# A change to a kernel

A Trainium2 kernel in raw Bass. Each change is traced through the code before it is run; then its result is given, and at the end why.

## The inputs

From the reference program:

~~~python
kernel_name = 'mk_perceiver_d1_seqx_r2_0e7c76'
~~~

The reference program's inputs, by name, type and shape:

~~~text
x: float32 [8, 128, 512]
ctx_1024: float32 [8, 2048, 512]
L0_xattn_wq: float32 [512, 512]
L0_xattn_wk: float32 [512, 512]
L0_xattn_wv: float32 [512, 512]
L0_xattn_wo: float32 [512, 512]
L0_xattn_rel_bias: float32 [32, 16]
L0_attn_ln1_w: float32 [512]
L0_attn_ln2_w: float32 [512]
L0_attn_Wq: float32 [512, 512]
L0_attn_Wk: float32 [512, 512]
L0_attn_Wv: float32 [512, 512]
L0_attn_Wg: float32 [512, 512]
L0_attn_Wo: float32 [512, 512]
L0_attn_gamma: float32 [16]
L0_attn_gn_w: float32 [512]
L0_attn_gn_b: float32 [512]
L0_attn_gate_w: float32 [1408, 512]
L0_attn_up_w: float32 [1408, 512]
L0_attn_down_w: float32 [512, 1408]
L0_ffn_w_router: float32 [512, 8]
L0_ffn_b_router: float32 [8]
L0_ffn_w1: float32 [8, 512, 2048]
L0_ffn_b1: float32 [8, 2048]
L0_ffn_w2: float32 [8, 2048, 512]
L0_ffn_b2: float32 [8, 512]
~~~

## The kernel

This version passes the check below. Parts that the changes do not touch are left out, as marked.

~~~python
from contextlib import ExitStack
import concourse.bass as bass
from concourse import mybir
F32 = mybir.dt.float32
F32R = mybir.dt.float32r
I32 = mybir.dt.int32
U32 = mybir.dt.uint32
ALU = mybir.AluOpType
ACT = mybir.ActivationFunctionType
AX = mybir.AxisListType
P = 128
B, T, D = 8, 128, 512
# ... lines 13 to 18 left out
C = SRC // CS
# ... lines 20 to 24 left out
E = 8
F = 2048
FT = F // P
Q = FT // 4
MT = B * T // P + E
RING_BANKS = 5
# ... lines 31 to 51 left out
def ring_plan():
    place, user, last, count = {}, {}, {}, 0
    for t in range(STEPS):
# ... lines 55 to 57 left out
        for kind, n in turn:
            if 0 <= n < LAST_T:
                for j in range(HG):
                    at = count % RING_BANKS
                    place[kind, HG * n + j] = at
                    user[kind, HG * n + j] = last.get(at, ("none", 0))
                    last[at] = (kind, HG * n + j)
# ... lines 65 to 73 left out
def attention_phase(nc, env):
    bank = env["bank"]
    ring, misc, kv_bank, o_bank = bank[0:RING_BANKS], bank[5], bank[6], bank[7]
    ident = env["ident"]
    with ExitStack() as ctx:
        def sb(name, shape, dt=F32):
            return ctx.enter_context(nc.sbuf_tensor(name, shape, dt))
        def sem(name):
            return ctx.enter_context(nc.semaphore(name))
        w_hi, w_lo, h_hi, h_lo = env["w_hi"], env["w_lo"], env["h_hi"], env["h_lo"]
        x_res, z, ln1 = env["x_res"], env["z"], env["ln1_sb"]
        r_mv, r_small, r_eps = env["r_mv"], env["r_small"], env["r_eps"]
        wkv_hi, wkv_lo = [w[:].rearrange("p s c n -> p (s c) n") for w in (w_hi, w_lo)]
        ctx_hi, ctx_lo = [h[:].rearrange("p c b t -> p (c b t)").rearrange("p (u c s) -> p u c s", u=2, c=DC)
                          for h in (h_hi, h_lo)]
# ... lines 89 to 92 left out
        bias = x_res[:, 0:4].rearrange("p b d -> p (b d)").rearrange("p (u j w) -> p u j w", u=2, j=HG)
        shift0 = x_res[:, 4:8].rearrange("p b d -> p (b d)").rearrange("p (u j s t) -> p u j s t", u=2, j=HG, s=2)
# ... lines 95 to 117 left out
        normed, turned, copied = sem("normed"), sem("turned"), sem("copied")
# ... lines 119 to 143 left out
        with nc.Block() as block:
            @block.sync
            def _(sp):
# ... lines 147 to 168 left out
                def load_shift0(i):
                    if i < 2:
                        sp.wait_ge(q_mm, B)
                    else:
                        last = (i - 2) // G * C * G + (i - 2) % G
                        sp.wait_ge(shifted, HG * (last + 1))
# ... lines 175 to 184 left out
                sp.dma_start(ident[:], env["ident_in"][:]).then_inc(ident_in, 16)
# ... lines 186 to 197 left out
                for t in range(STEPS):
# ... lines 199 to 222 left out
                    if t == BIAS_FREE:
                        sp.wait_ge(biased, HG * G * B)
                        sp.wait_ge(x_stored, 16 * (1 + B // 2))
                        sp.dma_start(x_res[:, 0:B // 2], env["x_dram"].rearrange("b t d -> t b d")[:, 0:B // 2]
# ... lines 227 to 230 left out
                    if t == SHIFT0_FREE:
                        sp.wait_ge(shifted, HG * (LAST_U + G))
                        sp.wait_ge(x_stored, 16 * B)
                        sp.dma_start(x_res[:, B // 2:B - 1], env["x_dram"].rearrange("b t d -> t b d")[:, B // 2:B - 1]
                                     ).then_inc(res_in[1], 16)
            @block.gpsimd
            def _(pool):
                def low_part(n, i):
                    pool.wait_ge(ctx_hi_done, n * DC + i + 1)
                    pool.tensor_tensor(ctx_lo[:, n % 2, i, :], raw[:, i % 2] if n else ctx0[:, i],
                                       ctx_hi[:, n % 2, i, :].bitcast(F32), ALU.subtract).then_inc(ctx_lo_done, 1)
                def first_shift(i):
                    pool.wait_ge(shift0_in[i % 2], 16 * (i // 2 + 1))
                    pool.wait_ge(shift_out, i + 1)
                    for s in range(2):
                        pool.tensor_tensor(shift0[:, i % 2, :, s, :], shift0[:, i % 2, :, s, :], shift[:, i % G],
                                           ALU.add).then_inc(shift0_done, 1)
                def add_up(u):
# ... lines 249 to 252 left out
                    if c == 0:
                        if b:
                            pool.wait_ge(total_mm, (b - 1) * G + g + 1)
                        pool.tensor_tensor(total[:, g], parts[0], parts[1], ALU.add).then_inc(add_step, 1)
                        parts = parts[2:]
                    for i, part in enumerate(parts):
                        pool.wait_ge(add_step, adds_done(u) - len(parts) + i)
                        pool.tensor_tensor(total[:, g], total[:, g], part, ALU.add).then_inc(add_step, 1)
# ... lines 261 to 274 left out
            def _(act):
                def high_part(n, i):
# ... lines 277 to 282 left out
                    act.activation(ctx_hi[:, n % 2, i, :], raw[:, i % 2] if n else ctx0[:, i], ACT.Copy
                                   ).then_inc(ctx_hi_done, 1)
                def keep_k(t):
# ... lines 286 to 291 left out
                    act.activation(k[:, n % C, g, :], kv_bank[:], ACT.Copy).then_inc(kv_out, 1)
                def keep_v(t):
# ... lines 294 to 297 left out
                    act.activation(v[:, n % (C + 1), g, :], (o_bank if t < LAG else kv_bank)[:], ACT.Copy
# ... lines 299 to 303 left out
                def keep_query(b):
                    act.wait_ge(q_mm, b + 1)
                    act.activation(q_home[b], misc[:].rearrange("p (g t) -> p g t", g=G), ACT.Copy).then_inc(q_done, 1)
                def high_weights(i):
                    act.wait_ge(wv_in if i else wk_in, 16)
                    for c in range(i * DC, (i + 1) * DC):
                        act.activation(wkv_hi[:, c, :], w_raw[:, c, :], ACT.Copy).then_inc(w_hi_done, 1)
                def keep_shift(i):
# ... lines 312 to 315 left out
                    act.activation(shift[:, g], misc[:].rearrange("p (j t) -> p j t", j=HG), ACT.Copy
# ... lines 317 to 323 left out
                def high_h(b):
                    act.wait_ge(turned, B + b + 1)
                    for c in range(DC):
                        cp = act.activation(h_hi[:, c, b, :], ring[b % RING_BANKS][:, c * T:(c + 1) * T], ACT.Copy,
# ... lines 328 to 333 left out
                for t in range(STEPS):
# ... lines 335 to 351 left out
                    if 0 <= t - RK_STEP < DC:
                        act.wait_ge(rk_in, 16)
                        act.wait_ge(kv_mm, 2 * LAST_T)
                        act.activation(w_hi[:, 0, t - RK_STEP, :], rk_raw[:, t - RK_STEP, :], ACT.Copy
# ... lines 356 to 362 left out
            def _(dve):
                def shift_scores(u):
# ... lines 365 to 373 left out
                    for j in range(HG):
# ... lines 375 to 377 left out
                        if c == 0:
                            i0 = 2
                            dve.tensor_tensor(pT[:, u % 2, j, 0:2], sc[:, 0:2], shift0[:, g % 2, j], ALU.add)
                        dve.tensor_tensor(pT[:, u % 2, j, i0:], sc[:, i0:],
                                          shift[:, g, j].unsqueeze(1).broadcast_to([P, ST - i0, T]), ALU.add
                                          ).then_inc(shifted, 1)
                def maxima(a):
                    m, g = divmod(a, G)
                    b, c = divmod(m, C)
                    for j in range(HG):
# ... lines 388 to 390 left out
                        if c == 0:
# ... lines 392 to 394 left out
                            dve.tensor_tensor(sc[:, 0:BW], sc[:, 0:BW], bias[:, i % 2, j, :], ALU.add
# ... lines 396 to 408 left out
                def divide(b):
                    dve.wait_ge(o_mm, (b + 1) * C * G)
                    dve.wait_ge(rinv_done, (b + 1) * G)
                    dve.tensor_tensor(aT[:], o_bank[:].rearrange("p (g t) -> p g t", g=G), aT[:], ALU.mult
                                      ).then_inc(o_done, 1)
                def residual(b):
                    dve.wait_ge(wo_mm, b + 1)
                    dve.wait_ge(x_in, 16 * (b + 1))
                    dve.tensor_tensor(x_row[:] if b < B - 1 else x_res[:, b, :], misc[:], x_row[:], ALU.add
                                      ).then_inc(x_done, 1)
                def moment(b):
# ... lines 420 to 423 left out
                    dve.bn_stats(stats[:, b, :], x_res[:, b, :]).then_inc(moments, 1)
                    dve.wait_ge(moments, MOMENT_AT[b])
                    dve.bn_aggr(r_mv[:, b, :], stats[:, b, :]).then_inc(moments, 1)
                def scales(part, first):
# ... lines 428 to 431 left out
                    dve.tensor_tensor(r_small[:, 4, part], r_small[:, 1, part], r_small[:, 1, part], ALU.mult
                                      ).then_inc(moments, 1)
                    dve.wait_ge(moments, n + 2)
                    dve.tensor_tensor(r_small[:, 2, part], r_small[:, 4, part], r_mv[:, part, 1], ALU.mult
                                      ).then_inc(moments, 1)
                def scales_end(part, first):
# ... lines 438 to 441 left out
                    dve.tensor_tensor(r_small[:, 6, part], r_small[:, 1, part], r_small[:, 5, part], ALU.mult
                                      ).then_inc(moments, 1)
                    dve.wait_ge(moments, n + 5)
                def normalise(b):
                    dve.tensor_scalar(normal[:, b, :], x_res[:, b, :], r_mv[:, b, 0:1], r_small[:, 6, b:b + 1],
                                      ALU.subtract, ALU.mult).then_inc(normed, 1)
                def low_h(b):
                    dve.wait_ge(h_hi_done, b + 1)
                    for c in range(DC):
                        lo = dve.scalar_tensor_tensor(out=h_lo[:, c, b, :], in0=ring[b % RING_BANKS][:, c * T:(c + 1) * T],
                                                      scalar=ln1[:, c:c + 1], in1=h_hi[:, c, b, :].bitcast(F32),
                                                      op0=ALU.mult, op1=ALU.subtract)
                    lo.then_inc(h_lo_done, 1)
                def low_weights(i):
                    for c in range(i * DC, (i + 1) * DC):
                        dve.wait_ge(w_hi_done, c + 1)
                        dve.tensor_tensor(wkv_lo[:, c, :], w_raw[:, c, :], wkv_hi[:, c, :].bitcast(F32), ALU.subtract
# ... lines 459 to 473 left out
                dve.tensor_scalar(table, misc[0:H, 0:BL], eps[0:H, 1:2], None, ALU.subtract).then_inc(table_done, 1)
# ... lines 475 to 477 left out
                for b in range(B):
                    dve.tensor_scalar(xs[:, b, :], xs[:, b, :], mv[:, b, 0:1], std[:, 1, b:b + 1], ALU.subtract, ALU.mult
                                      ).then_inc(normed, 1)
                for b in range(B):
                    dve.wait_ge(turned, b + 1)
                    dve.tensor_copy(xT[b // 4][:, b % 4], ring[b % RING_BANKS][:].rearrange("p (c t) -> p c t", c=DC)
                                    ).then_inc(copied, 1)
                for t in range(STEPS):
# ... lines 486 to 501 left out
                    if 0 <= t - RK_STEP - 1 < DC:
                        c = t - RK_STEP - 1
                        dve.wait_ge(w_hi_done, 2 * DC + c + 1)
                        dve.tensor_tensor(w_lo[:, 0, c, :], rk_raw[:, c, :], w_hi[:, 0, c, :].bitcast(F32), ALU.subtract
# ... lines 506 to 530 left out
            def _(pe):
# ... lines 532 to 559 left out
                def scores(a):
# ... lines 561 to 567 left out
                    if a == 0:
                        pe.wait_ge(copied, B)
# ... lines 570 to 612 left out
                def spread(i):
# ... lines 614 to 621 left out
                    for j in range(HG):
                        h = HG * g + j
                        mm = pe.transpose(misc[:, j * T:(j + 1) * T], mneg[:, h:h + 1].broadcast_to([P, P]), ident[:])
# ... lines 625 to 638 left out
                def turn_x():
                    pe.wait_ge(ident_in, 32)
                    for b in range(B):
                        pe.wait_ge(normed, b + 1)
                        if b >= RING_BANKS:
                            pe.wait_ge(copied, b - RING_BANKS + 1)
                        for c in range(DC):
                            mm = pe.transpose(ring[b % RING_BANKS][:, c * T:(c + 1) * T], xs[:, b, c * P:(c + 1) * P],
                                              ident[:])
                        mm.then_inc(turned, 1)
                def turn_h(b):
# ... lines 650 to 654 left out
                    for c in range(DC):
                        mm = pe.transpose(ring[b % RING_BANKS][:, c * T:(c + 1) * T], normal[:, b, c * P:(c + 1) * P],
                                          ident[:])
                    mm.then_inc(turned, 1)
                def query(b):
# ... lines 660 to 664 left out
                    pe.wait_ge(copied, b + 1)
# ... lines 666 to 710 left out
def retention_phase(nc, env):
    bank, ident, x_res, z = env["bank"], env["ident"], env["x_res"], env["z"]
# ... lines 713 to 715 left out
    SLOT = {name: i % 2 for i, (name, _) in enumerate(WEIGHTS)}
    NTH = {name: i for i, (name, _) in enumerate(WEIGHTS)}
    with ExitStack() as ctx:
        def sb(name, shape, dt=F32):
            return ctx.enter_context(nc.sbuf_tensor(name, shape, dt))
        def sem(name):
            return ctx.enter_context(nc.semaphore(name))
        h_hi, h_lo, w_hi, w_lo = env["h_hi"], env["h_lo"], env["w_hi"], env["w_lo"]
# ... lines 724 to 744 left out
        v_step = sem("r_v_step")
# ... lines 746 to 748 left out
        s_mm, p_done, y_mm, y_out = sem("r_s_mm"), sem("r_p_done"), sem("r_y_mm"), sem("r_y_out")
# ... lines 750 to 752 left out
        y_hi_done, y_lo_done = sem("r_y_hi"), sem("r_y_lo")
# ... lines 754 to 759 left out
        with nc.Block() as block:
            @block.sync
            def _(sp):
                for i, (name, src) in enumerate(WEIGHTS):
# ... lines 764 to 769 left out
            def _(pool):
                pool.dma_start(ahead[:], env["ahead_in"]).then_inc(c_in, 16)
                pool.dma_start(causal[:], env["causal_in"]).then_inc(c_in, 16)
                pool.dma_start(gam[:], env["gamma"].unsqueeze(0).broadcast_to([P, H])).then_inc(c_in, 16)
# ... lines 774 to 777 left out
            def _(act):
                def weights(name):
# ... lines 780 to 782 left out
                    for c in range(DC):
                        act.activation(w_hi[:, SLOT[name], c, :], w_raw[:, SLOT[name], c, :], ACT.Copy
                                       ).then_inc(w_hi_done, 1)
                weights("rq")
                act.wait_ge(v_step, 1)
# ... lines 788 to 790 left out
                act.wait_ge(v_step, 3)
# ... lines 792 to 795 left out
                for b in range(B):
# ... lines 797 to 802 left out
                    act.activation(yT[:, :, b, :], bank[6 + b % 2][:].rearrange("p (g t) -> p g t", g=G), ACT.Copy
                                   ).then_inc(y_out, 1)
# ... lines 805 to 810 left out
                for b in range(B):
                    act.wait_ge(gated, b + 1)
                    act.activation(h_hi[:, :, b, :], yT[:, :, b, :], ACT.Copy).then_inc(y_hi_done, 1)
# ... lines 814 to 820 left out
            def _(dve):
                count = [0]
                def step(ins):
                    count[0] += 1
                    ins.then_inc(v_step, 1)
                    dve.wait_ge(v_step, count[0])
                def weights(name):
                    for c in range(DC):
                        dve.wait_ge(w_hi_done, (NTH[name] - 1) * DC + c + 1)
                        dve.tensor_tensor(w_lo[:, SLOT[name], c, :], w_raw[:, SLOT[name], c, :],
                                          w_hi[:, SLOT[name], c, :].bitcast(F32), ALU.subtract).then_inc(w_lo_done, 1)
# ... lines 832 to 840 left out
                def decays():
                    dve.wait_ge(c_in, 96)
                    dve.tensor_scalar(gtmp[:, 0, :], gam[:], 0.0, None, ALU.min)
                    step(dve.scalar_tensor_tensor(out=gtmp[:, 1, :], in0=gam[:], scalar=-1.0, in1=gam[:], op0=ALU.mult,
                                                  op1=ALU.max))
                    dve.wait_ge(a_step, 2)
                    step(dve.tensor_tensor(gtmp[:, 1, :], gtmp[:, 0, :], gtmp[:, 3, :], ALU.subtract))
                    for h in range(H):
                        st = dve.tensor_scalar(decay[:, h, :], ahead[:], gtmp[:, 1, h:h + 1], None, ALU.mult)
                    step(st)
                for n, job in enumerate(jobs):
# ... lines 852 to 860 left out
                    if LAST_JOB["rk"] + 1 <= n < LAST_JOB["rk"] + 1 + B:
                        b = n - LAST_JOB["rk"] - 1
                        dve.tensor_scalar(z[:, b, :], x_res[:, b, :], mv[:, b, 0:1], small[:, 1, b:b + 1],
                                          ALU.subtract, ALU.mult)
                weights("ro")
                dve.wait_ge(a_step, 3)
                step(dve.tensor_tensor(decay[:], decay[:], causal[:].unsqueeze(1).broadcast_to([P, H, T]),
                                       ALU.mult))
                def weigh(b):
# ... lines 870 to 872 left out
                    for j in range(HG):
                        dve.tensor_tensor(pT[:, b % 2, j], bank[j][:].rearrange("p (g t) -> p g t", g=G),
                                          decay_of[:, j], ALU.mult).then_inc(p_done, 1)
                def pair_stats(b):
                    dve.wait_ge(y_out, b + 1)
# ... lines 878 to 891 left out
                step(dve.tensor_tensor(rows[:, 0, :], pmv[:, :, 0], bank[0][:, 0:G * B], ALU.subtract))
                step(dve.tensor_tensor(rows[:, 1, :], rows[:, 0, :], rows[:, 0, :], ALU.mult))
                step(dve.tensor_tensor(rows[:, 6, :], rows[:, 1, :], pmv[:, :, 1], ALU.add))
                moment = count[0]
                dve.wait_ge(a_step, 4)
                step(dve.reciprocal(rows[:, 3, :], rows[:, 2, :]))
                step(dve.tensor_tensor(rows[:, 4, :].rearrange("p (b g) -> p b g", g=G),
                                       rows[:, 3, :].rearrange("p (b g) -> p b g", g=G),
                                       gnw[:].unsqueeze(1).broadcast_to([P, B, G]), ALU.mult))
                step(dve.tensor_tensor(rows[:, 0, :], rows[:, 4, :], bank[0][:, 0:G * B], ALU.mult))
                step(dve.tensor_tensor(rows[:, 5, :].rearrange("p (b g) -> p b g", g=G),
                                       gnb[:].unsqueeze(1).broadcast_to([P, B, G]),
                                       rows[:, 0, :].rearrange("p (b g) -> p b g", g=G), ALU.subtract))
                assert moment == MOMENT, moment
                dve.wait_ge(gate_done, B)
                def gate(b):
                    for g in range(G):
                        m = b * G + g
                        sc = dve.tensor_scalar(yT[:, g, b, :], yT[:, g, b, :], rows[:, 4, m:m + 1],
                                               rows[:, 5, m:m + 1], ALU.mult, ALU.add)
                    sc.then_inc(scaled, 1)
                    dve.wait_ge(scaled, b + 1)
                    dve.tensor_tensor(yT[:, :, b, :], yT[:, :, b, :], gT[:, :, b, :], ALU.mult).then_inc(gated, 1)
                def gate_lo(b):
                    dve.wait_ge(y_hi_done, b + 1)
                    dve.tensor_tensor(h_lo[:, :, b, :], yT[:, :, b, :], h_hi[:, :, b, :].bitcast(F32), ALU.subtract
                                      ).then_inc(y_lo_done, 1)
                def keep(b):
                    dve.wait_ge(o_mm, b + 1)
                    dve.tensor_tensor(z[:, b, :], bank[2 + b % 2][:], z[:, b, :], ALU.add).then_inc(o_out, 1)
                    dve.wait_ge(o_out, b + 1)
                    dve.tensor_tensor(x_res[:, b, :], x_res[:, b, :], z[:, b, :], ALU.add)
# ... lines 924 to 932 left out
            def _(pe):
                def project(n, name, g, f):
# ... lines 935 to 941 left out
                    for i, (hs, ws) in enumerate(((h_hi, w_hi), (h_hi, w_lo), (h_lo, w_hi))):
# ... lines 943 to 959 left out
                def mix(b):
                    pe.wait_ge(p_done, (b + 1) * HG)
                    if b >= 2:
                        pe.wait_ge(y_out, b - 1)
# ... lines 964 to 969 left out
                for n, job in enumerate(jobs):
# ... lines 971 to 978 left out
                pe.wait_ge(v_step, MOMENT)
                pe.matmul(bank[1][:, 0:G * B], blk[:], rows[:, 6, :], start=True, stop=True).then_inc(var_mm, 1)
                for b in range(B):
                    pe.wait_ge(y_lo_done, b + 1)
                    if b >= 2:
                        pe.wait_ge(o_out, b - 1)
                    for i, (ys, ws) in enumerate(((h_hi, w_hi), (h_hi, w_lo), (h_lo, w_hi))):
# ... lines 986 to 989 left out
def glu_phase(nc, env):
    bank, ident, x_res, z = env["bank"], env["ident"], env["x_res"], env["z"]
# ... lines 992 to 996 left out
    with ExitStack() as ctx:
        def sb(name, shape, dt=F32):
            return ctx.enter_context(nc.sbuf_tensor(name, shape, dt))
        def sem(name):
            return ctx.enter_context(nc.semaphore(name))
# ... lines 1002 to 1033 left out
        normed, flipped, copied, logit_mm = sem("f_normed"), sem("f_turned"), sem("f_copied"), sem("f_logit_mm")
        with nc.Block() as block:
            @block.sync
            def _(sp):
                sp.dma_start(ln2[:], env["ln2"]).then_inc(ln2_in, 16)
                sp.dma_start(wr[:], env["w_router"].rearrange("(c p) e -> p c e", p=P)).then_inc(ln2_in, 16)
                for k, (i0, i1) in enumerate(PIECES):
                    for j, name in enumerate(("gate", "up")):
# ... lines 1042 to 1053 left out
                for n, at, size in ROUTE_INPUTS:
                    rows = env[n] if n == "before_in" else env[n].unsqueeze(0).broadcast_to([P, size])
                    sp.dma_start(arena[:, at:at + size], rows).then_inc(env["route_in"], 16)
# ... lines 1057 to 1063 left out
            def _(act):
                def weights(n):
                    i = n % IT
                    if n < IT:
                        for k, piece in enumerate(PIECES):
# ... lines 1069 to 1072 left out
                    for j in range(2):
                        cp = act.activation(gu_hi[:, n % 2, j], raw[:, j, :, i * P:(i + 1) * P], ACT.Copy)
                    cp.then_inc(gu_hi_done, 1)
                def tokens(half):
# ... lines 1077 to 1079 left out
                    for b in range(half * HALF, (half + 1) * HALF):
                        act.wait_ge(turned, b + 1)
                        for c in range(DC):
                            cp = act.activation(hT_hi[:, c, b % HALF * T:(b % HALF + 1) * T],
                                                bank[b % 2][:, c * T:(c + 1) * T], ACT.Copy, scale=ln2[:, c:c + 1])
# ... lines 1085 to 1088 left out
                for half in range(2):
# ... lines 1090 to 1094 left out
                    for i in range(IT):
# ... lines 1096 to 1104 left out
                        if half == 0:
                            act.wait_ge(down_in[i % RING], (i // RING + 1) * 16)
                            act.activation(down_hi[:, i, :], down[:, i % RING, :], ACT.Copy).then_inc(down_hi_done, 1)
                        act.wait_ge(prod_done, n + 1)
                        act.activation(aT_hi[:, i, :], prod[:, n % 2, :], ACT.Copy).then_inc(a_hi_done, 1)
# ... lines 1110 to 1112 left out
            def _(dve):
# ... lines 1114 to 1116 left out
                for b in range(B):
                    dve.tensor_scalar(z[:, b, :], z[:, b, :], scale[:, b:b + 1], None, ALU.mult).then_inc(scaled, 1)
                def weights(n):
                    i = n % IT
                    dve.wait_ge(gu_hi_done, n + 1)
                    for j in range(2):
                        sub = dve.tensor_tensor(gu_lo[:, n % 2, j], raw[:, j, :, i * P:(i + 1) * P],
                                                gu_hi[:, n % 2, j].bitcast(F32), ALU.subtract)
                    sub.then_inc(gu_lo_done, 1)
                def tokens(b):
                    dve.wait_ge(h_hi_done, b + 1)
                    for c in range(DC):
                        cols = slice(b % HALF * T, (b % HALF + 1) * T)
                        sub = dve.scalar_tensor_tensor(out=hT_lo[:, c, cols], in0=bank[b % 2][:, c * T:(c + 1) * T],
                                                       scalar=ln2[:, c:c + 1], in1=hT_hi[:, c, cols].bitcast(F32),
                                                       op0=ALU.mult, op1=ALU.subtract)
                    sub.then_inc(h_lo_done, 1)
                def narrowed(b):
                    dve.wait_ge(down_mm, b + 1)
                    dve.tensor_tensor(x_res[:, b, :], bank[6 + b % 2][:], x_res[:, b, :], ALU.add).then_inc(down_out, 1)
                def moment(b):
                    dve.wait_ge(down_out, b + 1)
                    dve.bn_stats(stats[:, b, :], x_res[:, b, :]).then_inc(moment_step, 1)
# ... lines 1140 to 1146 left out
                def normal(b):
                    dve.tensor_scalar(z[:, b, :], x_res[:, b, :], mv[:, b, 0:1], small[:, 1, b:b + 1],
                                      ALU.subtract, ALU.mult).then_inc(normed, 1)
                def keep_turned(b):
# ... lines 1151 to 1153 left out
                    dve.tensor_copy(xnT, bank[0][:].rearrange("p (c t) -> p c t", c=DC)).then_inc(copied, 1)
                for half in range(2):
# ... lines 1156 to 1167 left out
                    for i in range(IT):
# ... lines 1169 to 1181 left out
                        if half == 0:
                            dve.wait_ge(down_hi_done, i + 1)
                            dve.tensor_tensor(down_lo[:, i, :], down[:, i % RING, :], down_hi[:, i, :].bitcast(F32),
                                              ALU.subtract).then_inc(down_lo_done, 1)
                        dve.wait_ge(silu_done, n + 1)
                        dve.tensor_tensor(prod[:, n % 2, :], bank[4 + n % 2][:], prod[:, n % 2, :], ALU.mult
                                          ).then_inc(prod_done, 1)
                        dve.wait_ge(a_hi_done, n + 1)
                        dve.tensor_tensor(aT_lo[:, i, :], prod[:, n % 2, :], aT_hi[:, i, :].bitcast(F32),
                                          ALU.subtract).then_inc(a_lo_done, 1)
# ... lines 1192 to 1198 left out
            def _(pe):
                def turn(b):
# ... lines 1201 to 1203 left out
                    for c in range(DC):
                        mm = pe.transpose(bank[b % 2][:, c * T:(c + 1) * T], z[:, b, c * P:(c + 1) * P], ident[:])
                    mm.then_inc(turned, 1)
                def narrow(b):
# ... lines 1208 to 1210 left out
                    for i in range(IT):
# ... lines 1212 to 1218 left out
                        for k, (a, w) in enumerate(((aT_hi, down_hi[:]), (aT_lo, down_hi[:]), (aT_hi, down_lo[:]))):
# ... lines 1220 to 1222 left out
                def flip(b):
                    pe.wait_ge(normed, b + 1)
                    if b:
                        pe.wait_ge(copied, b)
                    for c in range(DC):
                        mm = pe.transpose(bank[0][:, c * T:(c + 1) * T], z[:, b, c * P:(c + 1) * P], ident[:])
                    mm.then_inc(flipped, 1)
                def logits(b):
                    pe.wait_ge(copied, b + 1)
# ... lines 1232 to 1239 left out
                for half in range(2):
                    pe.wait_ge(h_lo_done, (half + 1) * HALF)
                    for i in range(IT):
# ... lines 1243 to 1246 left out
                        for j in range(2):
                            for k, (w, h) in enumerate(((gu_hi, hT_hi), (gu_lo, hT_hi), (gu_hi, hT_lo))):
# ... lines 1249 to 1270 left out
ROUTE_INPUTS = (("before_in", 4096, P), ("iota_in", 4224, P), ("b_router", 4480, E), ("index_in", 4488, E),
# ... lines 1272 to 1283 left out
def load_b2(sp, env, e, s):
    sp.dma_start(env["b2_sb"][:, s, :], env["b2"][bass.ds(e, 1), :].broadcast_to([P, D])).then_inc(env["b2_in"][s], 16)
def expert_phase(nc, env):
    bank, ident, x_res = env["bank"], env["ident"], env["x_res"]
# ... lines 1288 to 1291 left out
    with ExitStack() as ctx:
        def sb(name, shape, dt=F32):
            return ctx.enter_context(nc.sbuf_tensor(name, shape, dt))
        def sem(name):
            return ctx.enter_context(nc.semaphore(name))
# ... lines 1297 to 1301 left out
        h_hi = sb("hslotT_hi", [P, FT, P], F32R)
        h_lo = sb("hslotT_lo", [P, FT, P], F32R)
        y = sb("y", [P, D])
        def part(at, size):
            return arena[:, at:at + size]
        def by_token(at):
            return part(at, B * E).rearrange("p (b e) -> p b e", b=B)
        before, iota, br, index, starts, tiles, lower = [part(at, size) for _, at, size in ROUTE_INPUTS]
        lower = lower.rearrange("p (e f) -> p e f", e=E)
        ones = part(4352, P)
        spot = part(4608, B * P).rearrange("p (b t) -> p b t", b=B)
        logit, hit, mine, pos = [by_token(5632 + i * B * E) for i in range(4)]
        top, first, slot_f, count, ntile, base, upto = [part(5888 + i * E, E) for i in range(7)]
        over = part(5952, E * E).rearrange("p (e f) -> p e f", e=E)
# ... lines 1316 to 1333 stand in the diff
            @block.sync
            def _(sp):
                def load_second(k, s, e):
                    for q in range(Q):
                        sp.wait_ge(w2_lo_done, k * Q - Q + q + 1)
                        load_w2(sp, env, e, q)
                    load_b2(sp, env, e, s)
                def rows(k):
                    sp.dma_start(xs[:], env["xs_dram"][bass.ds(k * P, P), :]).then_inc(xs_in, 16)
# ... lines 1343 to 1348 stand in the diff
                load_b2(sp, env, 0, 0)
                sp.wait_ge(x_out, 16 * B)
                rows(1)
                sp.wait_ge(v_step, ROUTED)
                sp.wait_ge(turned, 1)
                e = expert_of(sp, env, 1)
                load_w1(sp, env, e, 1)
                load_b1(sp, env, e, 1)
                load_second(1, 1, e)
                last = last_pair(sp)
                with sp.Fori(1, last + 1) as i:
                    for s in range(2):
                        k = i * 2 + s
                        e = expert_of(sp, env, k)
                        sp.wait_ge(up_mm, k * Q - Q)
                        load_w1(sp, env, e, s)
                        sp.wait_ge(down_mm, k - 1)
                        load_b1(sp, env, e, s)
                        rows(k)
                        store(k - 2, s, y_out[s])
                        load_second(k, s, e)
# ... lines 1370 to 1376 stand in the diff
                sp.wait_ge(stored, 16 * B)
            @block.gpsimd
            def _(pool):
                pool.memset(ones, 1.0).then_inc(ones_set, 1)
                pool.wait_ge(v_step, SLOTS)
                for b in range(B):
# ... lines 1383 to 1393 stand in the diff
                    for q in range(Q):
                        if q == 0 and (not isinstance(k, int) or k):
                            act.wait_ge(down_mm, k)
                        act.wait_ge(w2_in[q], k * 16 + 16)
                        for j in range(4 * q, 4 * q + 4):
                            cp = act.activation(w2_hi[:, j, :], w2[:, j, :], ACT.Copy)
                        cp.then_inc(w2_hi_done, 1)
                        if q == 0:
                            act.wait_ge(w1_in[s], (i + 1) * 32)
                        act.wait_ge(up_mm, k * Q + q + 1)
                        if not (isinstance(k, int) and k == 0 and q < 2):
                            act.wait_ge(h_lo_done, k * Q + q - 1)
                        for j in range(4 * q, 4 * q + 4):
                            ge = act.activation(h[:, q % 2, j % 4, :], bank[1 + q][:, j % 4 * P:(j % 4 + 1) * P],
                                                ACT.Gelu, bias=b1[:, s, j:j + 1])
                        ge.then_inc(gelu_done, 1)
                        act.wait_ge(gelu_done, k * Q + q + 1)
# ... lines 1411 to 1419 stand in the diff
                def step(ins):
                    steps[0] += 1
                    ins.then_inc(v_step, 1)
                    dve.wait_ge(v_step, steps[0])
                def all_tokens(row):
                    return row.unsqueeze(1).broadcast_to([P, B, E])
                def route():
                    dve.wait_ge(env["route_in"], 16 * len(ROUTE_INPUTS))
                    step(dve.tensor_tensor(logit, bank[1][:, 0:B * E].rearrange("p (b e) -> p b e", b=B), all_tokens(br),
                                           ALU.add))
                    step(dve.tensor_reduce(top, logit, AX.X, ALU.max))
                    step(dve.tensor_tensor(hit, logit, top.unsqueeze(2).broadcast_to([P, B, E]), ALU.is_lt))
                    step(dve.scalar_tensor_tensor(out=hit, in0=hit, scalar=float(E), in1=all_tokens(index), op0=ALU.mult,
                                                  op1=ALU.add))
                    step(dve.tensor_reduce(first, hit, AX.X, ALU.min))
                    step(dve.tensor_tensor(mine, all_tokens(index), first.unsqueeze(2).broadcast_to([P, B, E]),
                                           ALU.is_equal))
                    assert steps[0] == MINE
                    dve.wait_ge(rank_mm, 1)
                    step(dve.tensor_copy(count, bank[3][:, 0:E]))
                    step(dve.tensor_tensor(over, count.unsqueeze(2).broadcast_to([P, E, E]),
                                           starts.unsqueeze(1).broadcast_to([P, E, E]), ALU.is_gt))
                    step(dve.tensor_reduce(ntile, over, AX.X, ALU.add))
                    step(dve.tensor_scalar(ntile[:, 0:1], ntile[:, 0:1], 1.0, None, ALU.max))
                    step(dve.tensor_tensor(over, lower, ntile.unsqueeze(1).broadcast_to([P, E, E]), ALU.mult))
                    step(dve.tensor_reduce(base, over, AX.X, ALU.add))
                    dve.wait_ge(rank_mm, 2)
                    step(dve.tensor_tensor(pos, bank[2][:, 0:B * E].rearrange("p (b e) -> p b e", b=B),
                                           all_tokens(base), ALU.add))
                    step(dve.tensor_tensor(pos, pos, mine, ALU.mult))
                    step(dve.tensor_reduce(slot_f, pos, AX.X, ALU.add))
                    for b in range(B):
                        dve.tensor_scalar(spot[:, b, :], iota, slot_f[:, b:b + 1], None, ALU.is_equal
                                          ).then_inc(spot_done, 1)
                        if b == 0:
                            step(dve.tensor_copy(slot_u[:], slot_f))
                    step(dve.scalar_tensor_tensor(out=upto, in0=ntile, scalar=float(P), in1=base, op0=ALU.mult, op1=ALU.add))
                    assert steps[0] == SLOTS, steps
                    step(dve.tensor_scalar(te[:, 0:1], upto[:, E - 1:E], 1.0 / P, 1.0, ALU.mult, ALU.subtract))
                    step(dve.tensor_copy(last_tile[:], te[:, 0:1]))
                    step(dve.tensor_scalar(env["last_pair"][:], last_tile[:], 1, None, ALU.logical_shift_right))
                    step(dve.tensor_tensor(past, tiles.unsqueeze(2).broadcast_to([P, MT, E]),
                                           upto.unsqueeze(1).broadcast_to([P, MT, E]), ALU.is_ge))
# ... lines 1463 to 1468 stand in the diff
                    dve.tensor_copy(xT[:], bank[0][:].rearrange("p (c t) -> p c t", c=DC)).then_inc(copied, 1)
                def tile(k):
                    for q in range(Q):
                        fours = slice(4 * q, 4 * q + 4)
                        dve.wait_ge(w2_hi_done, k * Q + q + 1)
                        for j in range(4 * q, 4 * q + 4):
                            sub = dve.tensor_tensor(w2_lo[:, j, :], w2[:, j, :], w2_hi[:, j, :].bitcast(F32),
                                                    ALU.subtract)
                        sub.then_inc(w2_lo_done, 1)
                        dve.wait_ge(h_hi_done, k * Q + q + 1)
                        dve.tensor_tensor(h_lo[:, fours, :], h[:, q % 2], h_hi[:, fours, :].bitcast(F32),
                                          ALU.subtract).then_inc(h_lo_done, 1)
                def finish(k, s, i):
                    dve.wait_ge(down_mm, k + 1)
                    dve.wait_ge(b2_in[s], (i + 1) * 16)
                    if not isinstance(k, int) or k:
                        dve.wait_ge(y_out[1 - s], (i + s) * 16)
                    dve.tensor_tensor(y[:], bank[5 + s][:], b2[:, s, :], ALU.add).then_inc(y_done, 1)
                route()
                turn(0)
                for s in range(2):
# ... lines 1490 to 1503 stand in the diff
                    pe.wait_ge(xs_in, k * 16)
                    pe.wait_ge(copied, k)
                    for c in range(DC):
                        mm = pe.transpose(bank[0][:, c * P:(c + 1) * P], xs[:, c * P:(c + 1) * P], ident[:])
                    mm.then_inc(turned, 1)
                def widen(k, s, i):
                    pe.wait_ge(copied, k + 1)
                    pe.wait_ge(w1_in[s], (i + 1) * 32)
                    for j in range(FT):
# ... lines 1513 to 1519 left out
                def narrow(k, s):
                    if not isinstance(k, int) or k > 1:
                        pe.wait_ge(y_done, k - 1)
                    for j in range(FT):
# ... lines 1524 to 1526 left out
                        for n, (a, w) in enumerate(((h_hi, w2_hi), (h_lo, w2_hi), (h_hi, w2_lo))):
# ... lines 1528 to 1534 left out
                def ranks():
                    pe.wait_ge(ones_set, 1)
                    pe.wait_ge(v_step, MINE)
# ... lines 1538 to 1541 left out
                    for b in range(B - 1):
                        mm = pe.matmul(bank[2][:, (b + 1) * E:B * E], ones,
                                       mine[:, b, :].unsqueeze(1).broadcast_to([P, B - 1 - b, E]), start=False,
                                       stop=(b == B - 2))
                    mm.then_inc(rank_mm, 1)
                def pick_first():
                    for c in range(DC):
                        for b in range(B):
                            if c == 0:
                                pe.wait_ge(spot_done, b + 1)
                            mm = pe.matmul(bank[0][:, c * P:(c + 1) * P], xn[:, b, c * P:(c + 1) * P], spot[:, b, :],
                                           start=(b == 0), stop=(b == B - 1))
                    mm.then_inc(turned, 1)
                ranks()
# ... lines 1556 to 1564 stand in the diff
    env["table_dram"] = nc.dram_tensor("bias_table", [H, BL], F32).ap()
    env["q_dram"] = nc.dram_tensor("q_scratch", [B, P, G, T], F32).ap()
    env["x_dram"] = nc.dram_tensor("x_scratch", [B, T, D], F32).ap()
    env["xs_dram"] = nc.dram_tensor("slots", [(MT + 1) * P, D], F32).ap()
    env["ctxT"] = ins["ctxT"].rearrange("b (c p) s -> b p c s", p=P)
    with ExitStack() as ctx:
        env["bank"] = [ctx.enter_context(nc.psum_tensor(f"bank{i}", [P, 512], F32)) for i in range(8)]
        env["ident"] = ctx.enter_context(nc.sbuf_tensor("ident", [P, P], F32))
        env["x_res"] = ctx.enter_context(nc.sbuf_tensor("x_res", [P, B, D], F32))
# ... lines 1574 to 1577 left out
        env["route_in"] = ctx.enter_context(nc.semaphore("f_route_in"))
        for name, n in (("w1_in", 2), ("w2_in", Q), ("b2_in", 2)):
            env[name] = [ctx.enter_context(nc.semaphore(f"e_{name}{i}")) for i in range(n)]
        with ExitStack() as layer:
            env["z_rms"] = layer.enter_context(nc.sbuf_tensor("z_rms", [P, 2, B], F32))
            with ExitStack() as shared:
                for name in ("w_hi", "w_lo"):
                    env[name] = shared.enter_context(nc.sbuf_tensor(name, [P, 2, DC, D], F32R))
                for name in ("h_hi", "h_lo"):
# ... lines 1587 to 1594 left out
        env["last_pair"] = ctx.enter_context(nc.sbuf_tensor("last_pair", [P, 1], I32))
# ... lines 1596 to 1598 left out
def bucket_of(rel):
    import math
    import numpy as np
    half, exact, far = NB // 2, NB // 4, 128
    dist = np.maximum(np.abs(rel), 1).astype(np.float32)
    steps = np.log(dist / np.float32(exact)) / np.float32(math.log(far / exact)) * np.float32(half - exact)
    large = np.minimum(exact + steps.astype(np.int32), half - 1)
    return (rel > 0) * half + np.where(np.abs(rel) < exact, np.abs(rel), large)
def constants():
    import numpy as np
    head = np.arange(P) // DH
    return {
        "ident_in": np.eye(P, dtype=np.float32),
        "onehot_in": (bucket_of(BL - T - np.arange(BL))[None, :] == np.arange(NB)[:, None]).astype(np.float32),
        "blk_in": (head[:, None] == head[None, :]).astype(np.float32) / np.float32(DH),
        "ahead_in": np.maximum(np.arange(T)[None, :] - np.arange(T)[:, None], 0).astype(np.float32),
        "causal_in": (np.arange(T)[None, :] >= np.arange(T)[:, None]).astype(np.float32),
        "before_in": (np.arange(T)[:, None] < np.arange(T)[None, :]).astype(np.float32),
        "index_in": np.arange(E, dtype=np.float32),
# ... lines 1618 to 1623 stand in the diff
    import numpy as np
    import concourse.bacc as bacc
    from concourse.bass_utils import run_bass_kernel_spmd
    arrays = {
        "x": inputs["x"],
        "ctxT": np.concatenate([inputs["ctx_1024"][:, BW - 1::-1], inputs["ctx_1024"][:, BW:]], axis=1).transpose(0, 2, 1),
        "wq": inputs["L0_xattn_wq"], "wk": inputs["L0_xattn_wk"],
        "wv": inputs["L0_xattn_wv"], "wo": inputs["L0_xattn_wo"],
        "rel_bias": inputs["L0_xattn_rel_bias"],
# ... lines 1633 to 1636 left out
        "ln1": inputs["L0_attn_ln1_w"].reshape(DC, P).T, "ln2": inputs["L0_attn_ln2_w"].reshape(DC, P).T,
        "gn_w": inputs["L0_attn_gn_w"].reshape(G, P).T, "gn_b": inputs["L0_attn_gn_b"].reshape(G, P).T,
        "w_router": inputs["L0_ffn_w_router"], "b_router": inputs["L0_ffn_b_router"],
        "w1": inputs["L0_ffn_w1"], "b1": inputs["L0_ffn_b1"].reshape(E, FT, P).transpose(0, 2, 1),
# ... lines 1641 to 1643 left out
    arrays = {k: np.ascontiguousarray(v) for k, v in arrays.items()}
    nc = bacc.Bacc("TRN2", target_bir_lowering=False, num_devices=1)
    ins = {k: nc.dram_tensor(k, v.shape, mybir.dt.from_np(v.dtype), kind="ExternalInput").ap()
# ... lines 1647 to 1650 left out
~~~

## The check

Each version is built for the chip and then run in the instruction-level simulator with its race detector on. The run must end, and the outputs must be finite and agree with the reference within bounds. A version can fail by a data race, a semaphore race, a deadlock, NaN or inf, wrong values, a read of memory that it has not written, or a refusal by the build. The simulator fills memory that was never written with NaN and refuses most reads of bytes that still belong to an earlier tile.

## Change 1, to the kernel above

~~~diff
--- before.py
+++ after.py
@@ -1316,18 +1316,27 @@
         past = part(6016, MT * E).rearrange("p (m e) -> p m e", m=MT)
         te = part(6144, MT)
         last_tile = sb("last_tile", [P, 1], I32)
+        slot_k = sb("slot_k", [P, B], F32)
+        last_slot = sb("last_slot", [P, 2], F32)
+        early = sb("early", [P, B], F32)
+        own_row = sb("own_row", [P, 1], F32)
+        found_at = h_hi[:, 0:B, :]
+        y_hi, y_lo = [h_lo[:, 4 * i:4 * i + 4, :].rearrange("p j t -> p (j t)") for i in range(2)]
+        out_bank = [1, 2, 3, 4, 5, 1, 2, 3]
         v_step, ones_set, rank_mm, spot_done, x_out = (sem("f_v_step"), sem("f_ones"), sem("f_rank_mm"),
                                                        sem("f_spot"), sem("f_x_out"))
-        MINE, SLOTS, ROUTED = 6, 17, 24
+        MINE, SLOTS, ROUTED = 6, 17, 29
         back = w1[0].rearrange("p c n -> p (c n)")[:, 0:B * D].rearrange("p (b d) -> p b d", b=B)
         xs_in = sem("e_xs_in")
         y_out = [sem(f"e_y_out{i}") for i in range(2)]
-        last_out = sem("e_last_out")
+        spread_mm, found, y_hi_done, y_lo_done, out_mm = (sem("e_spread_mm"), sem("e_found"), sem("e_y_hi"),
+                                                          sem("e_y_lo"), sem("e_out_mm"))
         w2_hi_done, w2_lo_done, h_hi_done, h_lo_done = sem("e_w2_hi"), sem("e_w2_lo"), sem("e_h_hi"), sem("e_h_lo")
         turned, copied, up_mm, gelu_done = sem("e_turned"), sem("e_copied"), sem("e_up_mm"), sem("e_gelu")
         down_mm, y_done = sem("e_down_mm"), sem("e_y_done")
         sum_done, stored = sem("e_sum"), sem("e_stored")
-        back_in = [sem(f"e_back_in{b}") for b in range(B)]
+        back_in = [sem(f"e_back_in{i}") for i in range(2)]
+        back_added = sem("e_back_added")
         def last_pair(engine):
             return engine.value_load(env["last_pair"][0:1, 0:1], min_val=B * T // P // 2 - 1, max_val=MT // 2 - 1)
         with nc.Block() as block:
@@ -1343,6 +1352,7 @@
                 def store(k, s, out):
                     sp.wait_ge(y_done, k + 1)
                     sp.dma_start(env["xs_dram"][bass.ds(k * P, P), :], y[:]).then_inc(out, 16)
+                sp.dma_start(own_row[:], env["own_row_in"]).then_inc(env["route_in"], 16)
                 load_b1(sp, env, 0, 0)
                 for q in range(Q):
                     load_w2(sp, env, 0, q)
@@ -1370,7 +1380,6 @@
                 sp.wait_ge(down_mm, last * 2 + 1)
                 rows(last * 2 + 2)
                 store(last * 2, 0, y_out[0])
-                store(last * 2 + 1, 1, last_out)
                 for b in range(B):
                     sp.wait_ge(sum_done, b + 1)
                     sp.dma_start(env["out"][b], x_res[:, b, :]).then_inc(stored, 16)
@@ -1383,11 +1392,20 @@
                     pool.indirect_dma_start(out=env["xs_dram"][:, :],
                                             out_offset=bass.IndirectOffsetOnAxis(ap=slot_u[:, b:b + 1], axis=0),
                                             in_=xn[:, b, :], in_offset=None).then_inc(x_out, 16)
-                pool.wait_ge(last_out, 16)
+                pool.wait_ge(v_step, ROUTED)
+                last = last_pair(pool)
+                pool.wait_ge(y_out[1], last * 16)
+                pool.wait_ge(y_out[0], last * 16 + 16)
                 for b in range(B):
                     pool.indirect_dma_start(out=back[:, b, :], out_offset=None, in_=env["xs_dram"][:, :],
                                             in_offset=bass.IndirectOffsetOnAxis(ap=slot_u[:, b:b + 1], axis=0)
-                                            ).then_inc(back_in[b], 16)
+                                            ).then_inc(back_in[b // (B // 2)], 16)
+                for b in range(B):
+                    pool.wait_ge(back_in[b // (B // 2)], 16 * (B // 2))
+                    pool.tensor_scalar(back[:, b, :], back[:, b, :], early[:, b:b + 1], None, ALU.mult
+                                       ).then_inc(back_added, 1)
+                    pool.wait_ge(back_added, 2 * b + 1)
+                    pool.tensor_tensor(x_res[:, b, :], x_res[:, b, :], back[:, b, :], ALU.add).then_inc(back_added, 1)
             @block.scalar
             def _(act):
                 def tile(k, s, i):
@@ -1411,9 +1429,12 @@
                         act.activation(h_hi[:, 4 * q:4 * q + 4, :], h[:, q % 2], ACT.Copy).then_inc(h_hi_done, 1)
                 tile(0, 0, 0)
                 tile(1, 1, 0)
-                with act.Fori(1, last_pair(act) + 1) as i:
+                last = last_pair(act)
+                with act.Fori(1, last + 1) as i:
                     for s in range(2):
                         tile(i * 2 + s, s, i)
+                act.wait_ge(y_done, last * 2 + 2)
+                act.activation(y_hi, y[:], ACT.Copy).then_inc(y_hi_done, 1)
             @block.vector
             def _(dve):
                 steps = [0]
@@ -1463,6 +1484,12 @@
                     step(dve.tensor_reduce(te, past, AX.X, ALU.add))
                     step(dve.tensor_scalar(te, te, float(E - 1), None, ALU.min))
                     step(dve.tensor_copy(tile_expert[:], te))
+                    step(dve.tensor_copy(slot_k[:], slot_f))
+                    step(dve.tensor_copy(last_slot[:, 0:1], env["last_pair"][:]))
+                    step(dve.tensor_scalar(last_slot[:, 0:1], last_slot[:, 0:1], 2.0 * P, float(P), ALU.mult, ALU.add))
+                    step(dve.tensor_scalar(early[:], slot_k[:], last_slot[:, 0:1], None, ALU.is_lt))
+                    dve.wait_ge(env["route_in"], 16 * len(ROUTE_INPUTS) + 16)
+                    step(dve.tensor_tensor(last_slot[:, 1:2], last_slot[:, 0:1], own_row[:], ALU.add))
                     assert steps[0] == ROUTED, steps
                 def turn(k):
                     dve.wait_ge(turned, k + 1)
@@ -1490,14 +1517,22 @@
                     tile(s)
                     turn(s + 1)
                     finish(s, s, 0)
-                with dve.Fori(1, last_pair(dve) + 1) as i:
+                last = last_pair(dve)
+                with dve.Fori(1, last + 1) as i:
                     for s in range(2):
                         tile(i * 2 + s)
                         turn(i * 2 + s + 1)
                         finish(i * 2 + s, s, i)
+                dve.wait_ge(spread_mm, 2)
+                for i, at in enumerate((7, 0)):
+                    dve.tensor_scalar(found_at[:, 4 * i:4 * i + 4, :], bank[at][:].rearrange("p (b t) -> p b t", b=4),
+                                      last_slot[:, 1:2], None, ALU.is_equal).then_inc(found, 1)
+                dve.wait_ge(y_hi_done, 1)
+                dve.tensor_tensor(y_lo, y[:], y_hi.bitcast(F32), ALU.subtract).then_inc(y_lo_done, 1)
                 for b in range(B):
-                    dve.wait_ge(back_in[b], 16)
-                    dve.tensor_tensor(x_res[:, b, :], x_res[:, b, :], back[:, b, :], ALU.add).then_inc(sum_done, 1)
+                    dve.wait_ge(out_mm, b + 1)
+                    dve.wait_ge(back_added, 2 * b + 2)
+                    dve.tensor_tensor(x_res[:, b, :], bank[out_bank[b]][:], x_res[:, b, :], ALU.add).then_inc(sum_done, 1)
             @block.tensor
             def _(pe):
                 def turn(k):
@@ -1556,9 +1591,24 @@
                 pick_first()
                 tile(0, 0, 0)
                 tile(1, 1, 0)
-                with pe.Fori(1, last_pair(pe) + 1) as i:
+                last = last_pair(pe)
+                with pe.Fori(1, last + 1) as i:
                     for s in range(2):
                         tile(i * 2 + s, s, i)
+                pe.wait_ge(copied, last * 2 + 3)
+                for i, at in enumerate((7, 0)):
+                    for b in range(4):
+                        mm = pe.transpose(bank[at][:, b * T:(b + 1) * T],
+                                          slot_k[:, 4 * i + b:4 * i + b + 1].broadcast_to([P, P]), ident[:])
+                    mm.then_inc(spread_mm, 1)
+                pe.wait_ge(y_lo_done, 1)
+                for b in range(B):
+                    pe.wait_ge(found, b // 4 + 1)
+                    if b >= 5:
+                        pe.wait_ge(sum_done, b - 4)
+                    for i, part_of in enumerate((y_hi, y_lo)):
+                        mm = pe.matmul(bank[out_bank[b]][:], found_at[:, b, :], part_of, start=(i == 0), stop=(i == 1))
+                    mm.then_inc(out_mm, 1)
 def build(nc, ins, out):
     env = dict(ins)
     env["out"] = out
@@ -1618,6 +1668,7 @@
         "starts_in": np.arange(E, dtype=np.float32) * P,
         "tiles_in": np.arange(MT, dtype=np.float32) * P,
         "iota_in": np.arange(P, dtype=np.float32),
+        "own_row_in": np.arange(P, dtype=np.float32).reshape(P, 1),
         "lower_in": ((np.arange(E)[None, :] < np.arange(E)[:, None]) * P).astype(np.float32).reshape(-1),
     }
 def kernel(**inputs):
~~~

### Trace

1. The hunks, in order.
 - Setup: new SBUF `slot_k`, `last_slot`, `early`, `own_row`. `found_at` views `h_hi[:, 0:8]`; `y_hi`/`y_lo` view `h_lo`. `out_bank` is added, ROUTED goes 24→29, `last_out` is removed, `back_in` shrinks from eight to two, and five semaphores plus `back_added` are new.
 - SP: one new DMA into `own_row`, on `env["route_in"]`; the store of tile 2·last+1 is removed.
 - Pool: new waits before the gathers, then a multiply and an add into `x_res`.
 - ACT: `last` is held in a register; `y_hi` is written after the loop.
 - DVE: five route steps, `found_at`, `y_lo`, and new final sums.
 - PE: eight transposes into banks 7 and 0, then sixteen matmuls into `out_bank`.
 - Constants: `own_row_in`.

2. Step count. The added `step` calls are the `slot_k` copy, the `last_slot` copy, its scaling, `early`, and the `own_row` add. That is five, and 24+5=29 matches ROUTED. SLOTS=17 and MINE=6 lie before them. Each `step` waits for its own increment, so the in-place scaling of `last_slot` and its use as a scalar in `early` both read finished data.

3. Meaning of the values. `last_slot[:,0]` is 256·last+128, the first row of tile 2·last+1. `early` is 1 for slots below it. `last_slot[:,1]` adds the partition number. With last=3 the rows are 896 to 1023. A transposed column of `slot_k` puts token t's slot in column t of every partition, so `found_at[p,b,t]` is 1 exactly where that slot is row p of the last tile. This is the selection needed for `found_at.T @ y`.

4. Stores and the pool waits. In the loop `store(k - 2, s, y_out[s])` runs `last` times per s. The closing `store(last * 2, 0, y_out[0])` gives `y_out[0]` 16·(last+1) and `y_out[1]` 16·last. With last=3 these are 64 and 48, which are the two pool waits. `finish(2·last+1)` waits for `y_out[0]` at (last+1)·16 before overwriting `y`, so tile 2·last is stored before the final y arrives. No wait lacks its increment.

5. `back` lies in `w1[0]`. Can a gather overwrite weights in use? The last user of slot 0 is tile 2·last. The store of that tile follows `y_done`, hence `down_mm` at 2·last+1, which follows its widening on PE. The remaining tile uses slot 1, and no later `load_w1` goes to slot 0. The gathers are therefore safe as far as the printed readers show. Widen's operand lines are left out.

6. Pool arithmetic. `back_in[0]` and `back_in[1]` each receive four gathers and are awaited only at the full 64, so no partial count is used. For b=0 the multiply reaches 1, the wait is for 1, and the add reaches 2. For b=7 the values are 15 and 16. The wait separates the two Pool instructions, and DVE waits for 2b+2 before touching `x_res[:, b]`. All operands are SBUF, as Pool requires. Rows of the last tile that belong to tokens still hold the scattered `xn`; times 0 they contribute 0.

7. `h_hi` and `h_lo` reuse. `found_at` is written after `spread_mm` 2. The Trainium skill's TensorE page says matmuls start and complete in program order, so the earlier narrow matmuls have finished reading `h_hi`. `y_hi` waits for `y_done` at 2·last+2, which follows the last `down_mm`; `y_lo` waits for `y_hi_done`. Both views are four 128-column blocks, 512 columns, and F32R. The PE matmuls wait for `y_lo_done` and `found`.

8. PSUM. `copied` ends at 1+2·(last+1)=2·last+3, so bank 0 is free for the transposes. Bank 7 has no printed user in this phase. Banks 1 to 5 were read by Gelu and `finish`, both before `y_done` and so before `y_lo_done`. For b=5 PE waits for `sum_done` 1, the reader of bank 1; b=6 and b=7 wait for 2 and 3. No collision follows, and no waiting cycle: spread → found → y_lo → out → sum.

9. Padding rows. The final matmul contracts over all rows of `y`, so a NaN in a padding row would spread through 0·NaN. Does anything initialise `slots`? Those lines, if any, are left out. `rows(last * 2 + 2)` of the passing code reads a tile that no printed store or token scatter fills, and the check refuses unwritten reads, so initialisation elsewhere is plausible. It stays a lesser open risk.

10. `route_in`. The earlier phase issues, per entry of `ROUTE_INPUTS`, `sp.dma_start(arena[:, at:at + size], rows).then_inc(env["route_in"], 16)`. `route()` begins with `dve.wait_ge(env["route_in"], 16 * len(ROUTE_INPUTS))`. The new line `sp.dma_start(own_row[:], env["own_row_in"]).then_inc(env["route_in"], 16)` is issued at the start of the SP block, with no wait printed ahead of it. Can its 16 count towards DVE's first wait? With N entries, N·16 is intended to mean all arena rows landed. Now (N+1)·16 are available, and N·16 can be made of `own_row` plus only part of the others.

11. Does queue order save it? Both come from SP, but the Trainium skill's DMA page says completion is not FIFO per issuing engine, that HWDGE can post part of a DMA's count at once, and that two DMAs in flight on one semaphore let a wait pass before the first has landed. Does the phase boundary save it? The first printed consumer of `route_in` is the very wait in `route()`, and nothing printed on SP waits for it before `own_row`. A barrier between engines would order the issue of the loads, not their completion. Lines 1057 to 1063 are left out and could hold a wait on it, but the DVE wait in this phase would then be redundant.

12. The later wait at `16 * len(ROUTE_INPUTS) + 16` covers the full total and is sound for `own_row` itself. It comes at the 29th step, after `br`, `index`, `starts` and the others have been read under the weaker wait. The first wait thus has an ambiguous meaning independent of data. The kernel elsewhere splits semaphores per slot (`w2_in[q]`), where such counts would otherwise mix.

13. Ranking. The selection, banks, counts and buffer reuse close in steps 2 to 8. The fault met first is the shared `route_in`: an extra unordered DMA increment can satisfy DVE's first wait. The ensuing unordered arena read is its consequence. NaN from padding is only possible. The forecast is a semaphore race at the start of `route()`, with the unseen lines as the main doubt.

Verdict before the run: it fails with a semaphore race (chance of passing: 24 in 100).

### Result

The version failed with a semaphore race.

~~~text
SemaphoreRace: DVE (I-20625) waits for semaphore $100 f_route_in >= 112, which can be met by SP (I-18382) (incremented it to 16), SP (I-18383) (incremented it to 32), SP (I-18384) (incremented it to 48), SP (I-18385) (incremented it to 64), SP (I-18386) (incremented it to 80), SP (I-18387) (incremented it to 96), SP (I-18388) (incremented it to 112) and also by SP (I-18383) (incremented it to 32), SP (I-18384) (incremented it to 48), SP (I-18385) (incremented it to 64), SP (I-18386) (incremented it to 80), SP (I-18387) (incremented it to 96), SP (I-18388) (incremented it to 112), SP (I-19977) (incremented it to 128): on hardware the wait may pass after either.
~~~

## Trying a fix

Step 10 found it: DVE's wait for `f_route_in` >= 112 is the 7·16 wait opening `route()`; I-18382 to I-18388 are the seven arena loads. I-19977, reaching 128, is the `own_row` load, whose 16 can replace I-18382's. That load needs its own semaphore.

~~~diff
--- before.py
+++ after.py
@@ -1338,4 +1338,5 @@
         back_in = [sem(f"e_back_in{i}") for i in range(2)]
         back_added = sem("e_back_added")
+        own_row_loaded = sem("e_own_row")
         def last_pair(engine):
             return engine.value_load(env["last_pair"][0:1, 0:1], min_val=B * T // P // 2 - 1, max_val=MT // 2 - 1)
@@ -1353,5 +1354,5 @@
                     sp.wait_ge(y_done, k + 1)
                     sp.dma_start(env["xs_dram"][bass.ds(k * P, P), :], y[:]).then_inc(out, 16)
-                sp.dma_start(own_row[:], env["own_row_in"]).then_inc(env["route_in"], 16)
+                sp.dma_start(own_row[:], env["own_row_in"]).then_inc(own_row_loaded, 16)
                 load_b1(sp, env, 0, 0)
                 for q in range(Q):
@@ -1489,5 +1490,5 @@
                     step(dve.tensor_scalar(last_slot[:, 0:1], last_slot[:, 0:1], 2.0 * P, float(P), ALU.mult, ALU.add))
                     step(dve.tensor_scalar(early[:], slot_k[:], last_slot[:, 0:1], None, ALU.is_lt))
-                    dve.wait_ge(env["route_in"], 16 * len(ROUTE_INPUTS) + 16)
+                    dve.wait_ge(own_row_loaded, 16)
                     step(dve.tensor_tensor(last_slot[:, 1:2], last_slot[:, 0:1], own_row[:], ALU.add))
                     assert steps[0] == ROUTED, steps
~~~

`f_route_in` again ends at 112, so DVE's first wait needs all seven arena loads. The new semaphore has one increment of 16 and one wait for 16, which covers `own_row`. It costs one more semaphore, likely within the limit. The main risk is a fault in the new tail that this early stop hid, such as an uninitialised padding row; the printed counts and buffer reuse there close. Chance of passing: 80 in 100.

The patched version passed the check.

The run confirms that a semaphore of its own for the `own_row` load removes the race, and that the check finds no other fault in the new tail; the patched version was not run on a chip. The patch cures the fault: each of the two printed waits now needs every increment of its semaphore. It adds no order between the loads, keeps the whole change and costs one semaphore. Issuing the load only after DVE's first wait has passed would also mend it, so a semaphore of its own is not the only remedy.

## Why change 1 failed

A wait for at least a count must not be satisfiable by different sets of increments. Among equal DMA increments, none of them waited for before, as here, one outside the counted set is safe only when it is ordered after the wait or after the counted increments. The rule behind the DMA case is on the Trainium skill's DMA page, which step 11 names. Before the change, the first wait asked for the semaphore's full total, so no load could stand in for another.

By that page a chip could read an arena row before it landed; no chip run shows how often (not run).

The trace in hindsight. The forecast was right, and steps 10 and 11 decided it. The failing result settles the doubt about the left-out lines: nothing there ordered the new increment after the wait or after the earlier loads. Steps 5, 9 and 11 touched left-out lines. Step 9's initialisation of padding rows was a guess; the patched version ran the final matmuls with finite outputs, so no NaN from padding reached them in this check, though the printed lines still do not show what fills those rows. Step 4 closed the Pool waits on counts alone and did not test their ordering; the patched version passed with them unchanged.

To carry over. When a change adds a DMA to a semaphore that already has a wait for the earlier total, check that the new increment is ordered after that wait or after the increments which it counts; a later wait for the larger total does not mend the first one.
